# A change to a kernel

A Trainium2 kernel in raw Bass. Each change is traced through the code before it is run; then its result is given, and at the end why.

## The inputs

From the reference program:

~~~python
kernel_name = 'mk_seq_postln_d4_jaxref_r8_10c649'
~~~

The reference program's inputs, by name, type and shape:

~~~text
L0_attn_x: float32 [2, 512, 256]
L0_attn_wq: float32 [256, 256]
L0_attn_wk: float32 [256, 256]
L0_attn_wv: float32 [256, 256]
L0_attn_wu: float32 [256, 256]
L0_attn_wo: float32 [256, 256]
L0_ffn_Wg: float32 [8, 256, 256]
L0_ffn_Wu: float32 [8, 256, 256]
L0_ffn_Wd: float32 [8, 256, 256]
L0_ffn_Ga: float32 [2, 256, 64]
L0_ffn_Gb: float32 [2, 64, 256]
L0_ffn_Ua: float32 [2, 256, 64]
L0_ffn_Ub: float32 [2, 64, 256]
L0_ffn_Da: float32 [2, 256, 64]
L0_ffn_Db: float32 [2, 64, 256]
L0_ffn_Wr: float32 [256, 8]
L0_ffn_temperature: float32 [1]
L1_attn_w_q: float32 [256, 2048]
L1_attn_w_kv: float32 [256, 1024]
L1_attn_w_dense: float32 [2048, 256]
L1_ffn_wg: float32 [32, 256]
L1_ffn_w1: float32 [32, 256, 96]
L1_ffn_v1: float32 [32, 256, 96]
L1_ffn_w2: float32 [32, 96, 256]
L2_attn_W_kvD: float32 [64, 256]
L2_attn_W_qD: float32 [64, 256]
L2_attn_W_kU: float32 [128, 64]
L2_attn_W_vU: float32 [256, 64]
L2_attn_W_qU: float32 [128, 64]
L2_attn_W_rk: float32 [128, 256]
L2_attn_W_rq: float32 [128, 64]
L2_attn_W_o: float32 [256, 256]
L2_ffn_w_up_q: int32 [1024, 256]
L2_ffn_w_up_scale: float32 [1024, 4]
L2_ffn_b_up: float32 [1024]
L2_ffn_w_up_lora_a: float32 [256, 16]
L2_ffn_w_up_lora_b: float32 [16, 1024]
L2_ffn_w_down_q: int32 [256, 1024]
L2_ffn_w_down_scale: float32 [256, 16]
L2_ffn_b_down: float32 [256]
L2_ffn_w_down_lora_a: float32 [1024, 16]
L2_ffn_w_down_lora_b: float32 [16, 256]
L3_attn_Wq: float32 [256, 2048]
L3_attn_Wk: float32 [256, 2048]
L3_attn_Wv: float32 [256, 2048]
L3_attn_Wo: float32 [2048, 256]
L3_attn_lambda_q1: float32 [64]
L3_attn_lambda_k1: float32 [64]
L3_attn_lambda_q2: float32 [64]
L3_attn_lambda_k2: float32 [64]
L3_attn_gn_weight: float32 [2048]
L3_attn_gn_bias: float32 [2048]
L3_ffn_w1: float32 [704, 256]
L3_ffn_w2: float32 [704, 256]
L3_ffn_w3: float32 [256, 704]
~~~

## The kernel

This version passes the check below. Parts that the changes do not touch are left out, as marked.

~~~python
import math
from contextlib import ExitStack
import concourse.bass as bass
from concourse import mybir
P = 128
F32 = mybir.dt.float32
BF16 = mybir.dt.bfloat16
I32 = mybir.dt.int32
F32R = mybir.dt.float32r
ALU = mybir.AluOpType
ACT = mybir.ActivationFunctionType
AX = mybir.AxisListType
D = 256
NT = 8
T = NT * P
DC = D // P
BATCH = 2
SEQ = T // BATCH
HALF = 512
# ... lines 20 to 26 left out
    def __init__(self, sem, base=0):
        self.sem, self.base, self.n = sem, base, 0
# ... lines 29 to 61 left out
    for slot in range(2):
# ... lines 63 to 68 left out
        for slot in range(2):
# ... lines 70 to 74 left out
    def __init__(self, nc, env, name, st, out, whole, acc, acc_ready, first_bank=0):
        self.nc, self.env, self.out, self.whole, self.acc, self.acc_ready = nc, env, out, whole, acc, acc_ready
# ... lines 77 to 88 left out
        nc, env, x_tok = self.nc, self.env, self.env.x_tok
        for half in range(2):
# ... lines 91 to 100 left out
        for half in range(2):
# ... lines 102 to 121 left out
        nc, env, x_tok = self.nc, self.env, self.env.x_tok
        for half in range(2):
# ... lines 124 to 126 left out
        for half in range(2):
# ... lines 128 to 168 left out
def finish_layer(nc, env, name, nk, hidden, w, out=None, exact_w=False, whole=True, nxt=None):
    bank = env.bank
    SLOTS = min(nk, 4)
    with Stage(nc, name) as st:
# ... lines 173 to 237 left out
        def _(sp):
            if nxt:
                nxt.load(sp)
            close.sync(sp)
class Prefetch:
    SHAPES = {}
    SEMS = ()
    def __init__(self, nc, env, name):
        self.nc, self.env, self.name = nc, env, name
    @classmethod
    def size(cls):
        return sum(-(-4 * math.prod(shape[1:]) // 32) * 32 for shape, _ in cls.SHAPES.values())
    def place(self, top):
        nc = self.nc
        nc.sbuf_top = top
        self.t = {n: nc.alloc_sbuf_tensor(f"{self.name}_{n}", shape, dt, side="right") for n, (shape, dt) in self.SHAPES.items()}
        self.sem = {n: nc.alloc_semaphore(f"{self.name}_{n}") for n in self.SEMS}
        self.low = nc.sbuf_top
    def load(self, sp):
        pass
class GoldenPrefetch(Prefetch):
    E, F, R, NL = 8, 256, 64, 2
    SHAPES = {"w_router": ([P, DC, E], F32), "temperature": ([P, 1], F32), "before": ([P, E, E], F32),
              "w_nat": ([P, 2, 2, DC, F], F32), "lora_a": ([P, 3, NL, DC, 2, R], F32), "lora_b": ([P, 3, NL, D], F32)}
    SEMS = ("small_loaded", "lora_loaded", "w_loaded0", "w_loaded1")
    def load_experts(self, sp, e, slot):
        for part, n in enumerate(("Wg", "Wu")):
            sp.dma_start(self.t["w_nat"][:, slot, part],
                         self.env.src[f"L0_ffn_{n}"][e].rearrange("(c p) f -> p c f", p=P)).then_inc(self.sem[f"w_loaded{slot}"], 16)
    def load(self, sp):
        src, t = self.env.src, self.t
        sp.dma_start(t["w_router"][:], src["L0_ffn_Wr"].rearrange("(c p) e -> p c e", p=P)).then_inc(self.sem["small_loaded"], 16)
        sp.dma_start(t["temperature"][:], src["L0_ffn_temperature"].partition_broadcast(P)).then_inc(self.sem["small_loaded"], 16)
        sp.dma_start(t["before"][:], src["const_before"]).then_inc(self.sem["small_loaded"], 16)
        for slot in range(2):
            self.load_experts(sp, self.NL + slot, slot)
        for i, n in enumerate("GUD"):
            for twin in range(2):
                sp.dma_start(t["lora_a"][:, i, :, :, twin, :],
                             src[f"L0_ffn_{n}a"].rearrange("e (c p) r -> p e c r", p=P)).then_inc(self.sem["lora_loaded"], 16)
                sp.dma_start(t["lora_b"][twin * self.R:(twin + 1) * self.R, i],
                             src[f"L0_ffn_{n}b"].rearrange("e r f -> r e f")).then_inc(self.sem["lora_loaded"], 16)
class GroupedPrefetch(Prefetch):
    HPG, HD, GROUPS = 4, 128, 4
    SHAPES = {"wq_g": ([P, DC, HPG * HD], F32), "wk_g": ([P, DC, HD], F32), "wv_g": ([P, DC, HD], F32),
              "wq_hi": ([P, DC, HPG * HD], F32R), "wq_lo": ([P, DC, HPG * HD], F32R),
              "wk_hi": ([P, DC, HD], F32R), "wk_lo": ([P, DC, HD], F32R), "zeros": ([P, 1, 1], F32)}
    SEMS = ("w_loaded", "zeroed", "w_rounded", "w_split")
    def load(self, sp, g=0):
        wq = self.env.src["L1_attn_w_q"].rearrange("(c p) e -> p c e", p=P)
        wkv = self.env.src["L1_attn_w_kv"].rearrange("(c p) e -> p c e", p=P)
        loaded = self.sem["w_loaded"]
        sp.dma_start(self.t["wq_g"][:], wq[:, :, bass.ts(g, self.HPG * self.HD)]).then_inc(loaded, 16)
        sp.dma_start(self.t["wk_g"][:], wkv[:, :, bass.ts(g, self.HD)]).then_inc(loaded, 16)
        sp.dma_start(self.t["wv_g"][:], wkv[:, :, self.GROUPS * self.HD:][:, :, bass.ts(g, self.HD)]).then_inc(loaded, 16)
    def split(self, pool, g=0):
        nc, t, rounded = self.nc, self.t, self.sem["w_rounded"]
        if isinstance(g, int):
            nc.gpsimd.memset(t["zeros"][:], 0.0).then_inc(self.sem["zeroed"], 1)
            pool.wait_ge(self.sem["zeroed"], 1)
        pool.wait_ge(self.sem["w_loaded"], g * 48 + 48)
        for n in "kq":
            raw = t[f"w{n}_g"]
            nc.gpsimd.tensor_tensor(t[f"w{n}_hi"][:], raw[:], t["zeros"][:].to_broadcast([P, DC, raw.shape[2]]), ALU.add).then_inc(rounded, 1)
        for i, n in enumerate("kq"):
# ... lines 303 to 312 stand in the diff
    SHAPES = {"down_nat": ([P, D], F32), "rk_nat": ([P, 2, D], F32), "up_nat": ([P, 6, P], F32), "o_nat": ([P, DC, D], F32),
              "cos": ([P, SEQ], F32), "sin": ([P, SEQ], F32)}
    SEMS = ("w_loaded", "table_loaded", "up_cleared")
    def clear(self, pool):
        self.nc.gpsimd.memset(self.t["up_nat"][:], 0.0).then_inc(self.sem["up_cleared"], 1)
    def load(self, sp):
        src, t, L, loaded, tables = self.env.src, self.t, self.L, self.sem["w_loaded"], self.sem["table_loaded"]
        W = lambda n: src[f"L2_attn_W_{n}"]
        sp.dma_start(t["down_nat"][0:L, :], W("kvD")).then_inc(loaded, 16)
        sp.dma_start(t["down_nat"][L:P, :], W("qD")).then_inc(loaded, 16)
        sp.dma_start(t["rk_nat"][:, 0, :], W("rk")).then_inc(loaded, 16)
        for o in range(2):
            sp.dma_start(t["rk_nat"][o:P:2, 1, :], W("rk")[1 - o:P:2, :]).then_inc(loaded, 16)
        sp.wait_ge(self.sem["up_cleared"], 1)
        up = t["up_nat"]
        sp.dma_start(up[:, self.KU, 0:L], W("kU")).then_inc(loaded, 16)
        sp.dma_start(up[:, self.QU, L:P], W("qU")).then_inc(loaded, 16)
        sp.dma_start(up[:, self.RQ, L:P], W("rq")).then_inc(loaded, 16)
        for o in range(2):
            sp.dma_start(up[o:P:2, self.RQ_SWAP, L:P], W("rq")[1 - o:P:2, :]).then_inc(loaded, 16)
        sp.dma_start(up[:, self.VU:self.VU + 2, 0:L], W("vU").rearrange("(c p) l -> p c l", p=P)).then_inc(loaded, 16)
        sp.dma_start(t["o_nat"][:], W("o").rearrange("(c p) d -> p c d", p=P)).then_inc(loaded, 16)
        sp.dma_start(t["cos"][:], src["const_cos"]).then_inc(tables, 16)
        sp.dma_start(t["sin"][:], src["const_sin"]).then_inc(tables, 16)
class LatentContext(Prefetch):
    SHAPES = {"ctx": ([P, DC, T], F32), "wo_t": ([P, DC, D], F32)}
class DifferentialPrefetch(Prefetch):
    HD = 128
    SHAPES = {"w": ([P, 2, 3, DC, HD], F32), "w_hi": ([P, 2, 2, DC, HD], F32R), "w_lo": ([P, 2, 2, DC, HD], F32R),
              "zeros": ([P, 1, 1], F32)}
    SEMS = ("w_loaded0", "w_loaded1", "zeroed", "w_rounded", "w_split")
    def load_head(self, sp, h, slot):
        for j, n in enumerate("kqv"):
            sp.dma_start(self.t["w"][:, slot, j], self.env.src[f"L3_attn_W{n}"].rearrange("(c p) e -> p c e", p=P)[:, :, bass.ts(h, self.HD)]
                         ).then_inc(self.sem[f"w_loaded{slot}"], 16)
    def load(self, sp):
        for slot in range(2):
            self.load_head(sp, slot, slot)
    def split_head(self, pool, head, slot, loaded):
        nc, t = self.nc, self.t
        pool.wait_ge(self.sem[f"w_loaded{slot}"], loaded)
        wide = lambda a: a.rearrange("p j c e -> p (j c) e")
        nc.gpsimd.tensor_tensor(wide(t["w_hi"][:, slot]), wide(t["w"][:, slot, 0:2]), t["zeros"][:].to_broadcast([P, 2 * DC, self.HD]),
# ... lines 356 to 359 left out
    def split(self, pool):
        self.nc.gpsimd.memset(self.t["zeros"][:], 0.0).then_inc(self.sem["zeroed"], 1)
        pool.wait_ge(self.sem["zeroed"], 1)
        for slot in range(2):
            self.split_head(pool, slot, slot, 48)
class TernaryPrefetch(Prefetch):
    H = 704
    HC = -(-H // P)
    LAST = H - (HC - 1) * P
    SHAPES = {"w1_nat": ([P, HC, D], F32), "w2_nat": ([P, HC, D], F32), "w3_nat": ([P, DC, H], F32)}
    SEMS = ("w_loaded0", "w_loaded1", "w_loaded2")
    def load(self, sp):
        H, HC, LAST = self.H, self.HC, self.LAST
        for i in range(2):
            w, nat, loaded = self.env.src[f"L3_ffn_w{i + 1}"], self.t[f"w{i + 1}_nat"], self.sem[f"w_loaded{i}"]
            sp.dma_start(nat[:, 0:HC - 1, :], w[0:(HC - 1) * P, :].rearrange("(c p) d -> p c d", p=P)).then_inc(loaded, 16)
            sp.dma_start(nat[0:LAST, HC - 1, :], w[(HC - 1) * P:H, :]).then_inc(loaded, 16)
        sp.dma_start(self.t["w3_nat"][:], self.env.src["L3_ffn_w3"].rearrange("(c p) h -> p c h", p=P)).then_inc(self.sem["w_loaded2"], 16)
def linear_attention(nc, env, pre, nxt):
    bank, x_tok, ident, src = env.bank, env.x_tok, env.ident, env.src
    HEADS, HD = 16, 16
    names = ["L0_attn_wq", "L0_attn_wk", "L0_attn_wv", "L0_attn_wu", "L0_attn_wo"]
    with Stage(nc, "linatt") as st:
        w_nat = st.sb("w_nat", [P, 5, DC, D])
# ... lines 384 to 396 left out
        with ExitStack() as inner:
# ... lines 398 to 401 left out
            w_loaded = [sem(f"w_loaded{i}") for i in range(3)]
# ... lines 403 to 425 left out
            def _(sp):
                sp.dma_start(x_tok[:], src["L0_attn_x"].rearrange("b (t p) d -> p (b t) d", p=P)).then_inc(x_loaded, 16)
                for i, n in enumerate(names):
                    sp.dma_start(w_nat[:, i], src[n].rearrange("(c p) d -> p c d", p=P)).then_inc(w_loaded[i // 2], 16)
# ... lines 430 to 443 left out
            def _(pe):
# ... lines 445 to 454 left out
                for c, first in w_jobs:
                    pe.wait_ge(w_loaded[first // 2], 32)
# ... lines 457 to 463 left out
                pe.wait_ge(w_loaded[2], 16)
# ... lines 465 to 600 left out
class GatedExperts:
    LAG = 3
    def __init__(self, nc, env, st, name, ch, groups, load_inc, wb_slots, scaled_slots, w_nat=None, w_loaded=None):
        self.nc, self.env, self.CH, self.K, self.groups, self.load_inc = nc, env, ch, 2 * ch, groups, load_inc
        self.wb_slots, self.scaled_slots = wb_slots, scaled_slots
        self.chunks = groups * ch
        self.w_nat = w_nat or st.sb("w_nat", [P, 2, 2, DC, ch * P])
# ... lines 608 to 616 left out
        self.zeros = st.sb("zeros", [P, HALF], BF16)
        self.cleared = st.sem("cleared")
        self.w_loaded = w_loaded or [st.sem("w_loaded0"), st.sem("w_loaded1")]
# ... lines 620 to 636 left out
    def started(self, k, back):
        return not isinstance(k, int) or k >= back
    def weights(self, q):
        return self.w_nat[:, q // self.CH % 2, :, :, q % self.CH * P:(q % self.CH + 1) * P]
    def wait_weights(self, eng, i, q):
        slot = q // self.CH % 2
        eng.wait_ge(self.w_loaded[slot], i * self.load_inc + (q // self.K + 1) * self.load_inc)
    def split_high(self, act, k, i, q):
        if q % self.CH == 0:
# ... lines 646 to 660 left out
    def down_high(self, act, k, q, down_w):
        if self.started(k, 2):
            act.wait_ge(self.used, k - 1)
        self.nc.scalar.activation(self.d_hi[:, q % 2:q % 2 + 1], down_w(k), ACT.Copy).then_inc(self.d_high, 1)
    def down_low(self, pool, k, q, down_w):
        pool.wait_ge(self.d_high, k + 1)
        if self.started(k, 2):
            pool.wait_ge(self.used, k - 1)
        self.nc.gpsimd.tensor_tensor(self.d_lo[:, q % 2:q % 2 + 1], down_w(k), self.d_hi[:, q % 2:q % 2 + 1].bitcast(F32),
                                     ALU.subtract).then_inc(self.d_split, 1)
# ... lines 671 to 676 left out
    def scalar_program(self, act, down_w, after):
        def turn(k, i, q, last):
# ... lines 679 to 683 left out
            if isinstance(k, int):
                after(k)
            if not (last and q >= self.K - 2):
# ... lines 687 to 699 stand in the diff
                dve.wait_ge(self.up_made, k * 2 + (half + 1))
                if self.started(k, self.scaled_slots):
                    dve.wait_ge(self.h_split, k - (self.scaled_slots - 1))
                self.nc.vector.tensor_tensor(self.scaled[:, q % self.scaled_slots, half * HALF:(half + 1) * HALF], self.gate[:, half, :],
                                             self.env.bank[2 * half + 1], ALU.mult).then_inc(self.mult, 1)
                if isinstance(k, int):
                    between(k, half)
            if self.started(k, 2):
# ... lines 708 to 714 stand in the diff
        self.close.vector(dve)
    def pool_program(self, pool, down_w, wb_wait):
        def turn(k, i, q, last):
            wb_wait(pool, k, i, q)
            for half in range(2):
                cols = slice(half * HALF, (half + 1) * HALF)
# ... lines 721 to 728 stand in the diff
    def tensor_program(self, pe, after):
        nc, env = self.nc, self.env
        def down(k, q, t, stop):
# ... lines 732 to 736 left out
        def turn(k, i, q, last):
# ... lines 738 to 748 left out
            if isinstance(k, int):
                after(k)
            if self.started(k, self.LAG):
                wait_down(k - self.LAG)
                if isinstance(k, int) and k == self.LAG:
                    pe.wait_ge(self.cleared, 1)
                    for b in range(4, 8):
                        nc.tensor.matmul(env.bank[b], env.identb[:], self.zeros[:], start=True, stop=False)
# ... lines 757 to 773 left out
def golden_experts(nc, env, pre, nxt):
    bank, x_feat, ident, src = env.bank, env.x_feat, env.ident, env.src
    E, F, R, NL = 8, 256, 64, 2
    FC = F // P
# ... lines 778 to 780 left out
    with Stage(nc, "golden") as st:
        w_router, temperature, before, lora_a, lora_b = (pre.t[n] for n in ("w_router", "temperature", "before", "lora_a", "lora_b"))
        small_loaded, lora_loaded = pre.sem["small_loaded"], pre.sem["lora_loaded"]
        inv_temp = st.sb("inv_temp", [P, 1])
        ge = GatedExperts(nc, env, st, "golden", FC, E, 32, 2, 4, pre.t["w_nat"], [pre.sem["w_loaded0"], pre.sem["w_loaded1"]])
        ge.wb_slot = lambda q: q // FC % 2
        low_w = st.sb("low_w", [P, NL, 2, DC, F])
        down_w = st.sb("down_w", [P, E * FC, D])
# ... lines 789 to 803 left out
        sem = lambda n: nc.alloc_semaphore(f"golden_{n}")
# ... lines 805 to 812 left out
        LOW_FIRST = (E - NL) * FC
        down_chunk = lambda k: down_w[:, ds(k + NL * FC)] if not isinstance(k, int) or k < LOW_FIRST else down_w[:, ds(k - LOW_FIRST)]
        @block.sync
        def _(sp):
            sp.dma_start(down_w[:], wd.rearrange("e (c p) d -> p (e c) d", p=P)).then_inc(down_loaded, 16)
# ... lines 818 to 822 left out
            def load(e, slot):
                for part, w in enumerate((wg, wu)):
                    sp.dma_start(ge.w_nat[:, slot, part], w[e].rearrange("(c p) f -> p c f", p=P)).then_inc(ge.w_loaded[slot], 16)
            def spread(e, slot):
                sp.dma_start(ge.wb[:, slot], w_dram[e].partition_broadcast(P)).then_inc(ge.wb_loaded[slot], 16)
            def load_at(g):
                e, slot = order[g], g % 2
                sp.wait_ge(ge.w_split, (g - 1) * FC)
                if e >= NL:
                    load(e, slot)
                else:
                    sp.wait_ge(merged, 6)
                    for part in range(2):
                        sp.dma_start(ge.w_nat[:, slot, part], low_w[:, e, part]).then_inc(ge.w_loaded[slot], 16)
# ... lines 837 to 843 left out
            for g in range(2, E):
                if g + 2 < E:
                    load_at(g + 2)
                sp.wait_ge(ge.weighted, (g - 1) * FC * 2)
                spread(order[g], g % 2)
        @block.gpsimd
        def _(pool):
            def wb_wait(pool, k, i, q):
                if q % FC == 0:
                    pool.wait_ge(ge.wb_loaded[ge.wb_slot(q)], i * 16 + 16)
            pool.wait_ge(b_high, 1)
            nc.gpsimd.tensor_tensor(b_lo[:], lora_b[:], b_hi[:].bitcast(F32), ALU.subtract).then_inc(b_low, 1)
            ge.pool_program(pool, down_chunk, wb_wait)
            if nxt:
                nxt.split(pool)
        @block.tensor
        def _(pe):
            pe.wait_ge(small_loaded, 48)
            for t in range(NT):
                for c in range(DC):
                    last = nc.tensor.matmul(bank[4][:, t * E:(t + 1) * E], x_feat[:, c, t * P:(t + 1) * P],
                                            w_router[:, c, :], start=c == 0, stop=c == 1)
# ... lines 866 to 873 left out
            def low_rank(job):
                i, e = job // NL, job % NL
                for c in range(DC):
                    for n, part in enumerate((b_hi, b_lo)):
# ... lines 878 to 901 left out
            ge.tensor_program(pe, after)
        @block.scalar
        def _(act):
# ... lines 905 to 908 left out
            for q in range(2):
                ge.split_high(act, q, 0, q)
# ... lines 911 to 918 left out
            def after(k):
                if k == 1:
                    for half in range(2):
# ... lines 922 to 927 stand in the diff
        def _(dve):
            steps = Steps(vec)
            bc = lambda a, n: a.unsqueeze(2).to_broadcast([P, NT, n])
            dve.wait_ge(small_loaded, 48)
# ... lines 932 to 935 left out
            for q in range(2):
                ge.split_low(dve, q, 0, q)
# ... lines 938 to 966 left out
            def merge(job):
                i, e = job // NL, job % NL
                whole = down_w[:, e * FC:(e + 1) * FC, :] if i == 2 else low_w[:, e, i]
# ... lines 970 to 973 left out
            def between(k, half):
                if (k, half) == (0, 0):
                    ranked()
                elif (k, half) == (0, 1):
# ... lines 978 to 980 left out
                elif (k, half) == (1, 1):
# ... lines 982 to 984 left out
            for i in range(3):
                dve.wait_ge(at_high, i + 1)
                low = at_parts[R:P, i].rearrange("r e d -> r (e d)")
                nc.vector.tensor_tensor(low, bank[5 + i][R:P, :], low.bitcast(F32), ALU.subtract).then_inc(at_low, 1)
            ge.vector_program(dve, between)
# ... lines 990 to 997 left out
def grouped_attention(nc, env, pre, nxt):
    bank, x_feat, src = env.bank, env.x_feat, env.src
    HEADS, GROUPS, HD = 16, 4, 128
    HPG = HEADS // GROUPS
# ... lines 1002 to 1004 left out
    with Stage(nc, "gqa") as st:
        w_dense = st.sb("w_dense", [P, HEADS, D])
        ctx = st.sb("ctx", [P, HEADS, T])
        wq_g, wk_g, wv_g = (pre.t[n] for n in ("wq_g", "wk_g", "wv_g"))
        wq_hi, wq_lo, wk_hi, wk_lo = (pre.t[n] for n in ("wq_hi", "wq_lo", "wk_hi", "wk_lo"))
        w_loaded, w_split = pre.sem["w_loaded"], pre.sem["w_split"]
        with Stage(nc, "gqa_att") as at:
# ... lines 1012 to 1027 left out
            jobs = [("k", 0, 0), ("q", 0, 0), ("k", 0, 1), ("v", 0, 0), ("q", 0, 1), ("v", 0, 1)]
            jobs += [("q", h, half) for h in range(1, HPG) for half in range(2)]
            EARLY = 4
            job_bank = lambda j: bank[(4, 5, 7)[j % 3]]
# ... lines 1032 to 1039 stand in the diff
                sp.wait_ge(dense_loaded, 16)
            @block.gpsimd
            def _(pool):
                with pool.Fori(1, GROUPS) as g:
                    pool.wait_ge(proj_made, g * JOBS)
                    pre.split(pool, g)
            @block.tensor
            def _(pe):
# ... lines 1048 to 1085 left out
                with pe.Fori(0, GROUPS) as g:
                    pe.wait_ge(w_loaded, g * 48 + 48)
# ... lines 1088 to 1104 left out
            def _(act):
                def read_projection(g, j):
# ... lines 1107 to 1111 left out
                    elif kind == "k":
# ... lines 1113 to 1122 left out
                def context(g, u):
                    h, b = u // BATCH, u % BATCH
                    act.wait_ge(ctx_made, g * UNITS + (u + 1))
                    nc.scalar.activation(ctx[:, bass.ds(g * HPG + h, 1), b * SEQ:(b + 1) * SEQ], bank[6][:].unsqueeze(1),
                                         ACT.Copy).then_inc(ctx_read, 1)
                with act.Fori(0, GROUPS) as g:
# ... lines 1129 to 1143 left out
            def _(dve):
# ... lines 1145 to 1159 left out
                with dve.Fori(0, GROUPS) as g:
                    maxima(g, 0)
                    normalise(g, 0)
                    for u in range(UNITS):
# ... lines 1164 to 1166 left out
                        nc.vector.tensor_copy(probs_t[:, 1, 0:3 * P], bank[5][:, 0:3 * P]).then_inc(t_read_dve, 1)
                        dve.wait_ge(t_made, g * (3 * UNITS) + (3 * u + 3))
                        nc.vector.tensor_copy(probs_t[:, 2, 0:2 * P], bank[7][:, 0:2 * P])
# ... lines 1170 to 1183 stand in the diff
            router_t = work.sb("router_t", [P, DC, E])
            down_w = work.sb("down_w", [P, GROUPS * CH, D])
            w_rows = work.sb("w_rows", [E, T])
            score = work.sb("score", [P, NT, E])
# ... lines 1188 to 1194 stand in the diff
            down_loaded = sem("down_loaded")
            rows_stored = sem("rows_stored")
            router_made, router_read, logits_made = sem("router_made"), sem("router_read"), sem("logits_made")
            exped, weighed, rows_made, rows_read = sem("exped"), sem("weighed"), sem("rows_made"), sem("rows_read")
            vec = sem("vec")
            block = work.block()
# ... lines 1201 to 1213 stand in the diff
                def spread(q):
                    g, m = q // CH, q % CH
                    first = EG * g + m
                    cut = F - m * (P - F)
                    for e, rows in ((first, slice(0, cut)), (first + 1, slice(cut, P))):
                        sp.dma_start(ge.wb[rows, m], w_dram[e].partition_broadcast(rows.stop - rows.start)).then_inc(ge.wb_loaded[m], 16)
                sp.wait_ge(rows_read, 2)
                sp.dma_start(w_dram, w_rows[:]).then_inc(rows_stored, 16)
                sp.wait_ge(rows_stored, 16)
                for q in range(CH):
                    spread(q)
# ... lines 1225 to 1231 stand in the diff
            @block.gpsimd
            def _(pool):
                if nxt:
                    nxt.clear(pool)
                def wb_wait(pool, k, i, q):
                    pool.wait_ge(ge.wb_loaded[q % CH], i * 64 + (q // CH + 1) * 32)
                ge.pool_program(pool, down_chunk, wb_wait)
            @block.tensor
            def _(pe):
                pe.wait_ge(small_loaded, 16)
                for c in range(DC):
                    last = nc.tensor.transpose(bank[7][:, c * E:(c + 1) * E], w_router[:, c * P:(c + 1) * P], ident[0:E, 0:E])
# ... lines 1244 to 1260 left out
                ge.tensor_program(pe, after)
            @block.scalar
            def _(act):
                act.wait_ge(router_made, 1)
                nc.scalar.activation(router_t[:].rearrange("p c e -> p (c e)"), bank[7][:, 0:DC * E], ACT.Copy).then_inc(router_read, 1)
                for q in range(2):
                    ge.split_high(act, q, 0, q)
                act.wait_ge(vec, 2)
                nc.scalar.activation(score[:], score[:], ACT.Exp).then_inc(exped, 1)
                def after(k):
                    if k == 1:
                        for half in range(2):
# ... lines 1273 to 1278 stand in the diff
                steps = Steps(vec)
                bc = lambda a: a.unsqueeze(2).to_broadcast([P, NT, E])
                logits = bank[6][:, 0:NT * E].rearrange("p (t e) -> p t e", e=E)
                for q in range(2):
                    ge.split_low(dve, q, 0, q)
# ... lines 1284 to 1289 stand in the diff
                    steps.do(dve, nc.vector.reciprocal(total[:], total[:]))
                    steps.do(dve, nc.vector.tensor_tensor(score[:], score[:], bc(total[:]), ALU.mult))
                    for t in range(NT):
                        steps.add(nc.vector.max(out=top[:, t, :], in_=score[:, t, :]))
                    steps.wait(dve)
                def chosen():
# ... lines 1296 to 1298 left out
                    steps.wait(dve)
                    steps.do(dve, nc.vector.scalar_tensor_tensor(score[:], rest[:], 0.0, score[:], ALU.is_lt, ALU.mult))
                    steps.do(dve, nc.vector.tensor_reduce(total[:], score[:], AX.X, ALU.add))
# ... lines 1302 to 1312 stand in the diff
    HALF_HD = HD // 2
    PAIR = 2
    PAIRS = HEADS // PAIR
# ... lines 1316 to 1326 left out
    with Stage(nc, "mla") as st:
        wo_t, ctx = nxt.t["wo_t"], nxt.t["ctx"]
        with Stage(nc, "mla_att") as at:
            down_nat, rk_nat, up_nat, o_nat, cos, sin = (pre.t[n] for n in ("down_nat", "rk_nat", "up_nat", "o_nat", "cos", "sin"))
            w_loaded, table_loaded = pre.sem["w_loaded"], pre.sem["table_loaded"]
# ... lines 1332 to 1361 left out
            KU, QU, RQ = pre.KU, pre.QU, pre.RQ
# ... lines 1363 to 1378 left out
            def _(sp):
                for half in range(2):
                    for kind, low in enumerate((nope_low, rope_low)):
                        sp.wait_ge(low, 2 * half + 1)
# ... lines 1383 to 1388 left out
            def _(pe):
                pe.wait_ge(w_loaded, 12 * 16)
# ... lines 1391 to 1488 left out
            def _(pool):
# ... lines 1490 to 1496 left out
                for half in range(2):
                    for kind, low in enumerate((nope_low, rope_low)):
                        pool.wait_ge(low, 2 * half + 2)
# ... lines 1500 to 1620 left out
def four_bit_ffn(nc, env, pre, nxt):
    bank, x_tok, ident, src = env.bank, env.x_tok, env.ident, env.src
    H, R, BLOCK = 1024, 16, 64
    HC = H // P
    W = lambda n: src[f"L2_ffn_{n}"]
    ctx, wo_t = pre.t["ctx"], pre.t["wo_t"]
    with Stage(nc, "q4") as st:
        down_t = st.sb("down_t", [P, HC, D])
        hidden = st.sb("hidden", [P, HC, T])
        with Stage(nc, "q4_up") as up:
            ctx_hi, ctx_lo = (up.sb(f"ctx_{n}", [P, DC, T], F32R) for n in ("hi", "lo"))
            wo_hi, wo_lo = (up.sb(f"wo_{n}", [P, DC, D], F32R) for n in ("hi", "lo"))
            zeros = up.sb("zeros", [P, HALF], BF16)
# ... lines 1634 to 1650 left out
            up_loaded, down_loaded, small_loaded, bias_loaded = sem("up_loaded"), sem("down_loaded"), sem("small_loaded"), sem("bias_loaded")
            cleared, ctx_high, wo_high, ctx_split, wo_split, projected = (
                sem(n) for n in ("cleared", "ctx_high", "wo_high", "ctx_split", "wo_split", "projected"))
# ... lines 1654 to 1664 left out
            def _(sp):
                sp.dma_start(up_q[:], W("w_up_q").rearrange("(c p) d -> p c d", p=P)).then_inc(up_loaded, 16)
                sp.dma_start(up_scale[:], W("w_up_scale").rearrange("(c p) k -> p c k", p=P)).then_inc(up_loaded, 16)
                for dst, dram in ((up_a[:], W("w_up_lora_a").rearrange("(c p) r -> p c r", p=P)), (up_b[:], W("w_up_lora_b")),
                                  (down_a[:], W("w_down_lora_a").rearrange("(c p) r -> p c r", p=P)), (down_b[:], W("w_down_lora_b")),
                                  (b_rows[:], W("b_up").rearrange("(c p) -> c p", p=P))):
                    sp.dma_start(dst, dram).then_inc(small_loaded, 16)
# ... lines 1672 to 1678 left out
            def _(pool):
                nc.gpsimd.memset(zeros[:], 0.0).then_inc(cleared, 1)
# ... lines 1681 to 1694 left out
            def _(pe):
# ... lines 1696 to 1711 left out
                pe.wait_ge(cleared, 1)
# ... lines 1713 to 1725 left out
                pe.wait_ge(small_loaded, 5 * 16)
# ... lines 1727 to 1764 left out
            def _(act):
# ... lines 1766 to 1772 left out
                for c in range(DC):
                    nc.scalar.activation(ctx_hi[:, c], ctx[:, c], ACT.Copy).then_inc(ctx_high, 1)
# ... lines 1775 to 1803 left out
            def _(dve):
                for c in range(DC):
                    dve.wait_ge(ctx_high, c + 1)
                    nc.vector.tensor_tensor(ctx_lo[:, c], ctx[:, c], ctx_hi[:, c].bitcast(F32), ALU.subtract).then_inc(ctx_split, 1)
# ... lines 1808 to 1814 left out
def differential_attention(nc, env, pre, nxt):
    bank, psum, x_feat, ident, src = env.bank, env.psum, env.x_feat, env.ident, env.src
    HEADS, DH = 16, 64
    HD = 2 * DH
# ... lines 1819 to 1823 left out
    with Stage(nc, "diff") as st:
# ... lines 1825 to 1830 left out
        with Stage(nc, "diff_att") as at:
# ... lines 1832 to 1836 left out
            w_loaded, w_split = [pre.sem["w_loaded0"], pre.sem["w_loaded1"]], pre.sem["w_split"]
# ... lines 1838 to 1876 left out
            def _(pe):
# ... lines 1878 to 1930 left out
                def turn(i, first, last):
                    for u in range(TURN):
# ... lines 1933 to 1949 left out
                        if projecting:
                            if u % 2 == 1:
                                pe.wait_ge(w_loaded[(u + 3) // 2 % 2], i * 48 + 96)
# ... lines 1953 to 1958 left out
                pe.wait_ge(w_loaded[0], 48)
# ... lines 1960 to 1968 left out
                pe.wait_ge(w_loaded[1], 48)
# ... lines 1970 to 2126 left out
        with Stage(nc, "diff_norm") as no:
# ... lines 2128 to 2134 left out
            zeros = no.sb("zeros", [P, HALF], BF16)
# ... lines 2136 to 2140 left out
            normed_act, cleared, shift_summed = no.sem("head_normed_act"), no.sem("cleared"), no.sem("shift_summed")
# ... lines 2142 to 2151 left out
            def _(dve):
# ... lines 2153 to 2176 left out
                dve.wait_ge(cleared, 3)
# ... lines 2178 to 2195 left out
            def _(pool):
                nc.gpsimd.memset(zeros[:], 0.0).then_inc(cleared, 1)
                nc.gpsimd.memset(ones[:].bitcast(F32), 1.0).then_inc(cleared, 1)
                nc.gpsimd.memset(shift_row[:, 1], 0.0).then_inc(cleared, 1)
                pool.wait_ge(cleared, 3)
# ... lines 2201 to 2207 left out
            def _(pe):
# ... lines 2209 to 2211 left out
                pe.wait_ge(cleared, 2)
# ... lines 2213 to 2292 left out
def ternary_ffn(nc, env, pre, nxt):
    bank, ident, src = env.bank, env.ident, env.src
    H, EPS = 704, 1e-8
    HC = -(-H // P)
    LAST = H - (HC - 1) * P
    rows = lambda c: P if c < HC - 1 else LAST
    with Stage(nc, "tern") as st:
        w_nat = [pre.t[f"w{i}_nat"] for i in (1, 2, 3)]
        w_loaded = [pre.sem[f"w_loaded{i}"] for i in range(3)]
# ... lines 2302 to 2309 left out
        with ExitStack() as inner:
            sem = lambda n: inner.enter_context(nc.semaphore(f"tern_{n}"))
            filled, cleared, summed, total_made, vec, quantised = (sem(n) for n in ("filled", "cleared", "summed", "total_made", "vec", "quantised"))
# ... lines 2313 to 2321 left out
            def _(dve):
                for i in range(2):
                    nc.vector.memset(w_nat[i][LAST:P, HC - 1, :], 0.0).then_inc(cleared, 1)
                nc.vector.memset(hidden[LAST:P, HC - 1, :], 0.0).then_inc(cleared, 1)
                nc.vector.tensor_scalar(w3_t[LAST:P, HC - 1, :], ident[LAST:P, 0:1].to_broadcast([P - LAST, D]), 0.0, None,
                                        ALU.mult).then_inc(cleared, 1)
                dve.wait_ge(cleared, 4)
                steps = Steps(vec)
                dve.wait_ge(w_loaded[0], 32)
# ... lines 2331 to 2354 left out
            def _(pe):
# ... lines 2356 to 2363 left out
                def transpose_weights(n):
# ... lines 2365 to 2368 left out
                    for k, hc in enumerate(hs):
                        r = rows(hc)
                        if i < 2:
                            last = nc.tensor.transpose(bank[n % 3][:, k * P:k * P + r], w_nat[i][0:r, hc, c * P:(c + 1) * P], ident[0:r, 0:r])
                        else:
                            for dc in range(DC):
                                last = nc.tensor.transpose(bank[n % 3][0:r, k * D + dc * P:k * D + (dc + 1) * P],
                                                           w_nat[2][:, dc, hc * P:hc * P + r], ident[:])
# ... lines 2377 to 2380 left out
                for j in range(2 * HC):
# ... lines 2382 to 2388 left out
                    for i, made in ((0, x1_made), (1, x2_made)):
                        for c in range(DC):
                            for n, part in enumerate((env.x_hi, env.x_lo)):
# ... lines 2392 to 2395 left out
            def _(act):
                act.wait_ge(cleared, 4)
                for i in (1, 2):
                    act.wait_ge(w_loaded[i], 32 if i < 2 else 16)
                    n = w_nat[i].shape[1] * w_nat[i].shape[2]
                    scratch = hidden[:, 2 * i - 2:2 * i, :].rearrange("p c t -> p (c t)")[:, 0:n]
                    nc.scalar.activation(scratch, flat[i], ACT.Abs, accum_out=row_sum[:, i:i + 1]).then_inc(summed_act, 1)
                def read_weights(n):
# ... lines 2404 to 2408 left out
                    elif rows(hs[1]) == P:
# ... lines 2410 to 2425 left out
        finish_layer(nc, env, "fin7", HC, hidden, w3_t, out=env.out if env.last == 8 else None, exact_w=True)
def program(nc, src, out, last=8):
    env = Env()
    env.golden = (1.0 / math.e, 0.5 - math.log(4.0 / 3.0), 0.5)
    env.src, env.out, env.last = src, out.rearrange("b s d -> (b s) d"), last
    with ExitStack() as keep:
        sb = lambda n, shape, dt=F32: keep.enter_context(nc.sbuf_tensor(n, shape, dt))
        env.x_tok = sb("x_tok", [P, NT, D])
        env.x_feat = sb("x_feat", [P, DC, T])
        env.x_hi = sb("x_hi", [P, DC, T], F32R)
        env.x_lo = sb("x_lo", [P, DC, T], F32R)
        env.ident = sb("ident", [P, P])
        env.head_mask = sb("head_mask", [P, P])
        env.identb = sb("identb", [P, P], BF16)
        env.causal = sb("causal", [P, P], BF16)
        env.eps = sb("eps", [P, 1])
        env.blank = sb("blank", [P, HALF], BF16)
        env.psum = keep.enter_context(nc.psum_tensor("psum", [P, 8, 512], F32))
        env.bank = [env.psum[:, i, :] for i in range(8)]
        top = nc.sbuf_top
        sizes = [p.size() if p else 0 for p in PREFETCH] + [0]
        ahead = [p(nc, env, f"ahead{i}") if p else None for i, p in enumerate(PREFETCH)] + [None]
        for i, layer in enumerate(LAYERS[:last]):
            nxt = ahead[i + 1] if i + 1 < last else None
            if nxt:
                if i + 1 in LATE or (i + 1) % 2 == 0:
                    nxt.place(top)
                else:
                    nxt.place(top - max(sizes[i], sizes[i + 2]))
            alive = [p.low for p in (ahead[i], nxt) if p and (p is not nxt or i + 1 not in LATE)]
            nc.sbuf_top = min(alive + [top])
            with nc.cleanup_on_exit():
                layer(nc, env, ahead[i], nxt)
# ... lines 2459 to 2465 stand in the diff
    p = np.arange(P)
    f32 = np.float32
    freqs = np.exp(np.arange(0, P, 2, dtype=f32) * f32(-np.log(10000.0) / P))
# ... lines 2469 to 2484 left out
    arrays, src = {}, {}
    for name, a in {**inputs, **constants()}.items():
        arrays[f"in_{name}"] = np.ascontiguousarray(a)
        src[name] = nc.dram_tensor(f"in_{name}", a.shape, mybir.dt.from_np(arrays[f"in_{name}"].dtype),
                                   kind="ExternalInput").ap()
# ... lines 2490 to 2493 left out
~~~

## The check

Each version is built for the chip and then run in the instruction-level simulator with its race detector on. The run must end, and the outputs must be finite and agree with the reference within bounds. A version can fail by a data race, a semaphore race, a deadlock, NaN or inf, wrong values, a read of memory that it has not written, or a refusal by the build. The simulator fills memory that was never written with NaN and refuses most reads of bytes that still belong to an earlier tile. The race detector takes semaphore waits and drains, with what follows from them, as order. Queue order serves between TensorE's matmuls and transposes, except in the row-tile case below; on another engine it does not order a compute instruction's write after an earlier compute instruction's read, whatever the distance. It also counts as data races, when nothing orders them, two engines on one PSUM bank and 32-partition quadrant, reads included; two matmuls from different row tiles of one tiling mode into one bank and quadrant; and two Pool instructions in which different Q7 cores both read or both write the same 16 partitions, the cores being counted from each operand's start partition. A wait on an engine's compute instruction covers its earlier compute instructions. Most reads of SBUF or PSUM bytes last written under another tensor's name are refused, padding included.

## Change 1, to the kernel above

~~~diff
--- before.py
+++ after.py
@@ -303,10 +303,19 @@
             pool.wait_ge(rounded, g * 2 + (i + 1))
             nc.gpsimd.tensor_tensor(t[f"w{n}_lo"][:], t[f"w{n}_g"][:], t[f"w{n}_hi"][:].bitcast(F32), ALU.subtract).then_inc(self.sem["w_split"], 1)
 class TopPrefetch(Prefetch):
-    SHAPES = {"w_router": ([32, D], F32)}
-    SEMS = ("small_loaded",)
+    EG, F = 4, 96
+    SHAPES = {"w_router": ([32, D], F32), "w_nat": ([P, 2, 2, DC, 4 * 96], F32)}
+    SEMS = ("small_loaded", "w_loaded0", "w_loaded1")
+    def load_group(self, sp, g, slot):
+        for k, n in enumerate(("w1", "v1")):
+            dram = self.env.src[f"L1_ffn_{n}"].rearrange("e (c p) f -> p c e f", p=P)
+            for c in range(DC):
+                sp.dma_start(self.t["w_nat"][:, slot, k, c].rearrange("p (e f) -> p e f", f=self.F),
+                             dram[:, c, bass.ts(g, self.EG), :]).then_inc(self.sem[f"w_loaded{slot}"], 16)
     def load(self, sp):
         sp.dma_start(self.t["w_router"][:], self.env.src["L1_ffn_wg"]).then_inc(self.sem["small_loaded"], 16)
+        for g in range(2):
+            self.load_group(sp, g, g)
 class LatentPrefetch(Prefetch):
     L = 64
     KU, QU, RQ, RQ_SWAP, VU = 0, 1, 2, 3, 4
@@ -687,13 +696,14 @@
                 self.split_high(act, k + 2, i, q + 2)
             if self.started(k, 2):
                 self.hidden_high(act, k - 2, q - 2)
-                self.down_high(act, k - 2, q - 2, down_w)
+                if not (isinstance(k, int) and k < 4):
+                    self.down_high(act, k - 2, q - 2, down_w)
         self.turns(act, turn)
         for k in (self.chunks - 2, self.chunks - 1):
             self.hidden_high(act, k, k % self.K)
             self.down_high(act, k, k % self.K, down_w)
         self.close.scalar(act)
-    def vector_program(self, dve, between):
+    def vector_program(self, dve, between, clear=True):
         def turn(k, i, q, last):
             for half in range(2):
                 dve.wait_ge(self.gate_read, k * 2 + (half + 1))
@@ -708,7 +718,8 @@
                 self.hidden_low(dve, k - 2, q - 2)
             if not (last and q >= self.K - 2):
                 self.split_low(dve, k + 2, i, q + 2)
-        self.nc.vector.memset(self.zeros[:], 0.0).then_inc(self.cleared, 1)
+        if clear:
+            self.nc.vector.memset(self.zeros[:], 0.0).then_inc(self.cleared, 1)
         self.turns(dve, turn)
         for k in (self.chunks - 2, self.chunks - 1):
             self.hidden_low(dve, k, k % self.K)
@@ -721,8 +732,10 @@
                 pool.wait_ge(self.mult, k * 2 + (half + 1))
                 self.nc.gpsimd.tensor_tensor(self.scaled[:, q % self.scaled_slots, cols], self.scaled[:, q % self.scaled_slots, cols],
                                              self.wb[:, self.wb_slot(q), cols], ALU.mult).then_inc(self.weighted, 1)
-            if self.started(k, 2):
+            if self.started(k, 4):
                 self.down_low(pool, k - 2, q - 2, down_w)
+        for k in range(2):
+            self.down_low(pool, k, k, down_w)
         self.turns(pool, turn)
         for k in (self.chunks - 2, self.chunks - 1):
             self.down_low(pool, k, k % self.K, down_w)
@@ -922,6 +935,8 @@
                         act.wait_ge(rows_made, half + 1)
                         nc.scalar.activation(w_rows[:, half * HALF:(half + 1) * HALF], bank[(4, 7)[half]][0:E, :], ACT.Copy).then_inc(rows_read, 1)
                     act.wait_ge(down_loaded, 16)
+                    for early in range(2):
+                        ge.down_high(act, early, early, down_chunk)
                     act.wait_ge(merged, 6)
             ge.scalar_program(act, down_chunk, after)
         @block.vector
@@ -1032,8 +1047,6 @@
             @block.sync
             def _(sp):
                 sp.dma_start(w_dense[:], src["L1_attn_w_dense"].rearrange("(h p) n -> p h n", p=P)).then_inc(dense_loaded, 16)
-                if nxt:
-                    nxt.load(sp)
                 with sp.Fori(0, GROUPS - 1) as i:
                     sp.wait_ge(proj_made, i * JOBS + JOBS)
                     pre.load(sp, i + 1)
@@ -1170,14 +1183,15 @@
                         nc.vector.tensor_copy(probs_t[:, 3, 0:P], bank[7][:, 2 * P:3 * P]).then_inc(t_read_dve, 1)
                         if u + 1 < UNITS:
                             normalise(g, u + 1)
-        finish_layer(nc, env, "fin2", HEADS, ctx, w_dense, out=env.out if env.last == 3 else None)
+        if nxt:
+            nc.sbuf_top = nxt.low
+        finish_layer(nc, env, "fin2", HEADS, ctx, w_dense, out=env.out if env.last == 3 else None, nxt=nxt)
 def top8_experts(nc, env, pre, nxt):
     bank, x_feat, ident, src = env.bank, env.x_feat, env.ident, env.src
     E, F = 32, 96
     EG = 4
     GROUPS = E // EG
     CH = EG * F // P
-    w1, v1 = (src[f"L1_ffn_{n}"].rearrange("e (c p) f -> p c e f", p=P) for n in ("w1", "v1"))
     with Stage(nc, "top8") as work:
         if True:
             w_router, small_loaded = pre.t["w_router"], pre.sem["small_loaded"]
@@ -1188,7 +1202,8 @@
             rest = work.sb("rest", [P, NT, E])
             top = work.sb("top", [P, NT, 8])
             total = work.sb("total", [P, NT])
-            ge = GatedExperts(nc, env, work, "top8", CH, GROUPS, 64, CH, 2 * CH)
+            ge = GatedExperts(nc, env, work, "top8", CH, GROUPS, 64, CH, 2 * CH, pre.t["w_nat"],
+                              [pre.sem["w_loaded0"], pre.sem["w_loaded1"]])
             ge.wb_slot = lambda q: q % CH
             w_dram = nc.dram_tensor("top8_w_dram", (E, T), F32).ap()
             sem = lambda n: nc.alloc_semaphore(f"top8_{n}")
@@ -1201,13 +1216,6 @@
             down_chunk = lambda k: down_w[:, ds(k)]
             @block.sync
             def _(sp):
-                def load(g, slot):
-                    for k, dram in enumerate((w1, v1)):
-                        for c in range(DC):
-                            sp.dma_start(ge.w_nat[:, slot, k, c].rearrange("p (e f) -> p e f", f=F),
-                                         dram[:, c, bass.ts(g, EG), :]).then_inc(ge.w_loaded[slot], 16)
-                for g in range(2):
-                    load(g, g)
                 sp.dma_start(down_w[:], src["L1_ffn_w2"].rearrange("e f d -> (e f) d").rearrange("(k p) d -> p k d", p=P)).then_inc(down_loaded, 16)
                 if nxt:
                     nxt.load(sp)
@@ -1225,7 +1233,7 @@
                 for g in range(GROUPS - 1):
                     if g + 2 < GROUPS:
                         sp.wait_ge(ge.w_split, (g + 1) * CH)
-                        load(g + 2, g % 2)
+                        pre.load_group(sp, g + 2, g % 2)
                     for m in range(CH):
                         sp.wait_ge(ge.weighted, (g * CH + m + 1) * 2)
                         spread((g + 1) * CH + m)
@@ -1273,6 +1281,8 @@
                             act.wait_ge(rows_made, half + 1)
                             nc.scalar.activation(w_rows[:, half * HALF:(half + 1) * HALF], bank[6 + half][0:E, :], ACT.Copy).then_inc(rows_read, 1)
                         act.wait_ge(down_loaded, 16)
+                        for early in range(2):
+                            ge.down_high(act, early, early, down_chunk)
                 ge.scalar_program(act, down_chunk, after)
             @block.vector
             def _(dve):
@@ -1284,6 +1294,7 @@
                 dve.wait_ge(logits_made, 1)
                 steps.do(dve, nc.vector.tensor_reduce(total[:], logits, AX.X, ALU.max))
                 steps.do(dve, nc.vector.tensor_tensor(score[:], logits, bc(total[:]), ALU.subtract))
+                nc.vector.memset(ge.zeros[:], 0.0).then_inc(ge.cleared, 1)
                 def normalised():
                     dve.wait_ge(exped, 1)
                     steps.do(dve, nc.vector.tensor_reduce(total[:], score[:], AX.X, ALU.add))
@@ -1302,11 +1313,10 @@
                     steps.do(dve, nc.vector.reciprocal(total[:], total[:]))
                     nc.vector.tensor_tensor(score[:], score[:], bc(total[:]), ALU.mult).then_inc(weighed, 1)
                 def between(k, half):
-                    if (k, half) == (0, 0):
-                        normalised()
-                    elif (k, half) == (0, 1):
+                    if (k, half) == (0, 1):
                         chosen()
-                ge.vector_program(dve, between)
+                normalised()
+                ge.vector_program(dve, between, clear=False)
 def latent_attention(nc, env, pre, nxt):
     bank, x_feat, ident, src = env.bank, env.x_feat, env.ident, env.src
     HEADS, HD, L = 16, 16, 64
@@ -2459,7 +2469,7 @@
 LAYERS = [linear_attention, golden_experts, grouped_attention, top8_experts, latent_attention, four_bit_ffn, differential_attention,
           ternary_ffn]
 PREFETCH = [None, GoldenPrefetch, GroupedPrefetch, TopPrefetch, LatentPrefetch, LatentContext, DifferentialPrefetch, TernaryPrefetch]
-LATE = {7}
+LATE = {3, 7}
 LAST = 8
 def constants():
     import numpy as np
~~~

### Trace

1. The hunks in order.
 - `TopPrefetch` gains `w_nat` ([P,2,2,DC,384] F32), semaphores `w_loaded0/1`, `load_group`, and loads of groups 0 and 1 in `load`.
 - `scalar_program` skips `down_high` at int k < 4.
 - `vector_program` gets `clear`.
 - `pool_program` runs `down_low` for chunks 0 and 1 before the turns, and the in-turn call starts at k = 4.
 - Golden `after(1)` issues two early `down_high`.
 - `grouped_attention` drops `nxt.load(sp)`, sets `nc.sbuf_top = nxt.low` and passes `nxt` to `finish_layer`.
 - `top8_experts` takes `w_nat` and its semaphores from `pre`, loses its own `load`, calls `pre.load_group`, issues two early `down_high`, takes the `zeros` memset out of `vector_program`, and moves `normalised()` ahead of the turns.
 - `LATE` becomes {3, 7}.

2. Load counts. `load_group` issues 2 parts × DC 2 = 4 DMAs of 16, so 64 per group, and `load_inc` stays 64. Groups 0 and 1 go to slots 0 and 1; group g+2 goes to slot g % 2 after `ge.w_split` reaches (g+1)*3. `wait_weights` for q = 0 asks 64 on slot 0 and for q = 3 asks 64 on slot 1. The counts agree.

3. Early `down_high`. Act at after(1) issues chunks 0 and 1; `started(0,2)` and `started(1,2)` are false, so no `used` wait. `d_high` goes 1, 2. Turns 2 and 3 skip it; turn 4 issues chunk 2 with `used >= 1`, giving 3. Pool asks `d_high` 1 and 2 before its turns, then 3 at turn 4. Slots of `d_hi` are q % 2: 0, 1, 0. The sequence is complete and in order.

4. Does Pool now block something act needs before after(1)? Pool holds at `d_high >= 1`. Act before that waits for `rows_made` and `down_loaded`. In golden the `merged` wait comes after the early calls, and `b_low` is issued by Pool before `pool_program`. Pool's turn 0 needed `wb_loaded` in any case, which follows `rows_read`, also from after(1). The first wait on `weighted` printed is later. No cycle shows.

5. Golden early chunks read `down_w[:, ds(k + NL * FC)]`, rows 4 and 5, while `merge` writes `down_w[:, e * FC:(e + 1) * FC]` for e = 0, 1, rows 0 to 3. They are disjoint, and `down_loaded` is waited first.

6. Top8 vector order. `steps.do` completes two steps, act waits `vec, 2`, runs Exp and signals `exped`; `normalised()` waits for that. Act's Exp stands before its turns, so nothing in the DVE turns is needed first. The moved memset increments `cleared` once, and `clear=False` removes the second. PE's `pe.wait_ge(cleared, 1)` still holds.

7. Placement in layer 2 (i = 2). `nxt` is index 3, in `LATE`, so `nxt.place(top)`. GroupedPrefetch was placed at i = 1 as index 2, even, also at top. Sizes: Grouped 4096 + 1024 + 1024 + 8192 + 2048 + 32 = 16416 bytes; Top 1024 + 12288 = 13312. They share bytes, but `alive` leaves out the late `nxt`, and the load now sits in fin2 after the `gqa_att` stage, the last printed user of Grouped's tensors. Whether the stage's end is a full barrier lies in left-out lines. `nc.sbuf_top = nxt.low` then keeps fin2's own buffers below Top.

8. Placement in layer 3 (i = 3). Here `pre` is TopPrefetch, and `nxt` is index 4, LatentPrefetch. The test is `if i + 1 in LATE or (i + 1) % 2 == 0: nxt.place(top)`; 4 is even, so Latent is placed at top. Formerly index 3 was odd and lay below, at `top - max(sizes[2], sizes[4])`; now it is at top too. With 7 this could not arise, as no layer comes after it. Do the two overlap while both live?
 `place` sets `nc.sbuf_top = top` and allocates downward. Top: `w_router` [top−1024, top), `w_nat` [top−13312, top−1024), slot 0 being [top−13312, top−7168) and slot 1 [top−7168, top−1024). Latent: `down_nat` [top−1024, top), `rk_nat` to top−3072, `up_nat` [top−6144, top−3072), `o_nat` to top−8192, `cos` to top−10240, `sin` to top−12288. Every Latent tensor lies on Top's bytes. `alive` only takes the minimum of the two lows and guards neither from the other.

9. Who touches them in top8? Pool's first instruction is `nxt.clear(pool)`, a memset of `up_nat`, over slot 1 of `w_nat`. No printed wait on `w_loaded1` comes before it in the Pool block, and those loads were started in fin2. Act later reads slot 1 for chunk 3, and nothing printed orders the memset against that read before Pool's turns begin.
 On SP, `nxt.load(sp)` follows the `down_w` DMA at once: `down_nat` lands on `w_router`, which PE reads in `nc.tensor.transpose(bank[7][...], w_router[...])` after only `small_loaded, 16`. SP waits for nothing from PE. `o_nat`, `cos` and `sin` wait only for `up_cleared` and land on slot 0, which act's `split_high(act, 0, 0, 0)` and DVE's `split_low` read at the start. The Trainium skill's DMA page leaves ordering to the completion semaphore, with waits done by the issuing sequencer; SP has no wait on these readers.

10. Which report comes first? The memset and the first Latent DMAs are issued at the start of top8 with no order against the PE, act and DVE reads. If a read falls after the overwrite, it meets bytes written under another tensor's name, or wrong weights. That depends on timing: the first reads are issued about when the DMAs start, and on a chip a DMA carries roughly 2 µs of fixed cost, so there the early reads likely precede the landing. The missing order is present on every schedule.

11. Forecast: the counts, early down splits and vector move hold. Putting index 3 into `LATE` puts Top's live `w_router` and `w_nat` under Latent's `down_nat` to `sin`. A data race between Latent's memset and loads and Top's loads and readers is expected first, ahead of a refused read of another tensor's bytes.

Verdict before the run: it fails with a data race (chance of passing: 3 in 100).

### Result

The version failed with a data race.

~~~text
RaceCondition: Single-core race (core 0)
WRITE(ahead4_up_nat) without proper synchronization with prior op WRITE(ahead3_w_nat) that updates ahead3_w_loaded1 to 16, but this WRITE only waited on ahead3_w_loaded1 >= 0 since its last clear or decrement (73 increments before that are not counted). The prior op is SDMA packets on HWDGE queue of SP (qSPDynamicHW) engines 0,1,2,3,4,5,6,7,8,9,10,11,12,13,14,15 (#69 on engine 0).
Prior Instruction I-4386 :  SP DMACopy out=[dt.float32@ahead3_w_nat_set+1536:[[3072, 128], [96, 4], [1, 96]]] in=[dt.float32@in_L1_ffn_w1_set+98304:[[96, 128], [24576, 4], [1, 96]]] queue=qSPDynamicHW mode=Copy oob_is_err=True cce_op=AluOpType.bypass single_packet=False ant_dge_precooked=True  update:S[ahead3_w_loaded1]+=16
Current Instruction I-4542 :  PL Memset out=[dt.float32@ahead4_up_nat_set:[[768, 128], [1, 768]]] mode=Const constant=0  update:S[ahead4_up_cleared]++1
~~~

## Trying a fix

Step 8 already found the placement fault, and step 9 the accesses. In the message, `PL Memset` of `ahead4_up_nat` is `nxt.clear(pool)`. Its bytes are those of `ahead3_w_nat` slot 1 (offset +1536), and it waited on `ahead3_w_loaded1 >= 0`. One repair to try is disjoint bytes for Top and Latent.

~~~diff
--- before.py
+++ after.py
@@ -2459,6 +2459,8 @@
             nxt = ahead[i + 1] if i + 1 < last else None
             if nxt:
-                if i + 1 in LATE or (i + 1) % 2 == 0:
+                if (i + 1) % 2 == 0:
                     nxt.place(top)
+                elif i + 1 in LATE:
+                    nxt.place(top - sizes[i + 2])
                 else:
                     nxt.place(top - max(sizes[i], sizes[i + 2]))
~~~

Top moves to [top−25600, top−12288), just below Latent's 12288 bytes, so the memset and Latent's loads no longer touch it. `sizes[8]` is 0, so index 7 stays at top. All load counts stay. The risk is space in fin2: 25600 bytes are held beside `ctx` and `w_dense`, against 13312 in the failing version, and its buffers are left out. Top8 itself holds fewer bytes than before the change. Passing is somewhat likelier than not. Chance of passing: 70 in 100.

The patched version passed the check.

The run confirms that fin2 has room with Top placed below Latent, and that no fault shows behind the first; the patched version was not run on a chip. The patch cures the fault by giving the two prefetches disjoint bytes, and adds no wait. It keeps every part of the change, and gives up 12288 more bytes below `top` during fin2 and top8 than the failing version did. Index 7 keeps its address, and the printed code shows no other place to mend.

## Why change 1 failed

The deciding rule, from the Trainium skill's DMA page, is that only the full completion semaphore shows that data has landed; on shared bytes the memset would have needed that wait. The wait alone would not have been enough, since the memset would then clear weights that act and DVE have yet to read. Before the change, index 3 went to `top - max(sizes[i], sizes[i + 2])`, that is `top` less 16416 bytes, clear of both neighbours, and `w_nat` was top8's own stage buffer. A chip would be harmed (not run): whichever write lands last, group 1's weights or the cleared `up_nat` is ruined.

The trace in hindsight. Step 8 decided it by laying out both prefetches in bytes; step 9 found the memset and the missing wait on `w_loaded1`. Step 9 has one false detail: "`o_nat`, `cos` and `sin` ... land on slot 0". `o_nat` covers `top`−8192 to `top`−6144 and slot 1 begins at `top`−7168, so half of `o_nat`, 1024 bytes, lies on slot 1. Step 10's timing of the early reads was a guess the result does not settle. Step 7 left the barrier after `gqa_att` to left-out lines; the patched version loads Top at the same point, on bytes that still partly overlap Grouped's, and passes. The overlap of Latent's DMAs with `w_router` and slot 0, also named in step 9, is gone in the patched version. Its run also found no fault in what steps 3 to 6 closed.

To carry over. When an index is added to a set that both excuses a prefetch from the live list and selects its address, work out its byte range against the prefetch of the next layer as well as the previous one, since its tensors are still live while the next is cleared and loaded.
